# A change to a kernel

A Trainium2 kernel in raw Bass. Each change is traced through the code before it is run; then its result is given, and at the end why.

## The inputs

From the reference program:

~~~python
kernel_name = 'mk_early_fusion_d2_tok_img512_r4_1bf166'
~~~

The reference program's inputs, by name, type and shape:

~~~text
x: float32 [32, 3, 96, 96]
txt: float32 [32, 77, 128]
L0_tok_W_main: float32 [64, 768]
L0_tok_b_main: float32 [64]
L0_tok_W_sx: float32 [16, 768]
L0_tok_b_sx: float32 [16]
L0_tok_W_sy: float32 [16, 768]
L0_tok_b_sy: float32 [16]
L0_tok_ln_g: float32 [128]
L0_tok_ln_b: float32 [128]
L0_attn_qkv1_w: float32 [128, 384]
L0_attn_qkv2_w: float32 [128, 384]
L0_attn_proj_w: float32 [128, 128]
L0_attn_conv1_w: float32 [16, 6]
L0_attn_conv1_b: float32 [16]
L0_attn_conv2_w: float32 [4, 16]
L0_attn_conv2_b: float32 [4]
L0_attn_chain_logit: float32 []
L0_ffn_Wg: float32 [128, 8]
L0_ffn_W1: float32 [8, 128, 256]
L0_ffn_b1: float32 [8, 256]
L0_ffn_W2: float32 [8, 256, 128]
L0_ffn_b2: float32 [8, 128]
L1_attn_Wq: float32 [128, 128]
L1_attn_bq: float32 [128]
L1_attn_Wk: float32 [128, 128]
L1_attn_bk: float32 [128]
L1_attn_Wv: float32 [128, 128]
L1_attn_bv: float32 [128]
L1_attn_Wo: float32 [128, 128]
L1_attn_bo: float32 [128]
L1_attn_rel_k: float32 [137, 16]
L1_attn_rel_v: float32 [137, 16]
L1_ffn_router_w: float32 [128, 8]
L1_ffn_router_b: float32 [8]
L1_ffn_Wi: float32 [8, 128, 512]
L1_ffn_Wh: float32 [8, 128, 512]
L1_ffn_b: float32 [8, 512]
L1_ffn_Wo: float32 [8, 128, 128]
L1_ffn_bo: float32 [8, 128]
~~~

## The kernel

This version passes the check below. Parts that the changes do not touch are left out, as marked.

~~~python
from contextlib import ExitStack, contextmanager
import numpy as np
import concourse.bass as bass
from concourse import mybir
F32 = mybir.dt.float32
F16 = mybir.dt.float16
ALU = mybir.AluOpType
ACT = mybir.ActivationFunctionType
AX_X = mybir.AxisListType.X
B = 32
NT = 36
TX = 77
N = NT + TX
D = 128
H = 8
# ... lines 16 to 18 left out
HB = 4
# ... lines 20 to 22 left out
    def done(self, instruction):
        instruction.then_inc(self.sem, 1)
        self.n += 1
        self.engine.wait_ge(self.sem, self.base + self.n)
# ... lines 27 to 37 left out
    def sb(self, name, shape, dtype=F32):
        return self.ctx.enter_context(self.nc.sbuf_tensor(f"{self.name}_{name}", shape, dtype))
# ... lines 40 to 46 left out
def signal(engine, instruction, sem, count):
    instruction.then_inc(sem, 1)
    engine.wait_ge(sem, count)
# ... lines 50 to 69 left out
def norm_and_turn(nc, name, h, hT, ps, ident, eps, hn=None, gate=None, gate_in=None, gate_count=0):
    M, G, BY_ACT = 8, B // 8, 6
# ... lines 72 to 147 left out
def front(nc, h, hT, ps, ident, eps, dram, next_loads, w_chain, next_in):
    CW, M, G, PARTS = 14, 8, B // 8, 4
    COLS = M * NT
    with Phase(nc, "front") as ph:
        sb = ph.sb
# ... lines 153 to 165 left out
        with ph.block() as block:
# ... lines 167 to 185 left out
            def _(pe):
# ... lines 187 to 201 left out
                def turn_tokens(g):
                    pe.wait_ge(s["tokT_ready"], g + 1)
                    after(pe, s["tok_normed"], M * (g - 1))
                    for i in range(M):
                        tr = pe.transpose(ps[0:NT, 2 + 2 * (g % 2) + i // 4, i % 4 * D:(i % 4 + 1) * D],
                                          tokT[:, g % 2, i * NT:(i + 1) * NT], ident[:])
                    tr.then_inc(s["tok_turned"], 1)
                def turn_rows(g):
                    for half in range(2):
                        after(pe, s["hT_ready"], 2 * (g - 1) + half + 1)
                        for i in range(4 * half, 4 * half + 4):
                            pe.wait_ge(s["row_normed"], M * g + i + 1)
                            tr = pe.transpose(ps[:, 6 + half, i % 4 * N:(i % 4 + 1) * N], hn[:, g % 2, i, :], ident[0:N, 0:N])
# ... lines 215 to 318 left out
def logic_attention(nc, h, hT, ps, ident, eps, dram):
    W = H * N
    R, G, C = 16, 7, 6
    RING, SAVED = 8, 5
    UNITS, STEPS, PAIRS = 15, 8, 4
    HALF = HB * N
    PV, FIRST = N + DK, 6
    CA, CB, GA, X, Y = 0, 2, 4, 6, 7
    SCORED = (0, 2, 4, 6)
    maps = nc.dram_tensor("la_maps", (SAVED, N, C, W), F32, kind="Internal").ap()
    with Phase(nc, "la") as ph:
        sb = ph.sb
# ... lines 331 to 342 left out
        consts_in = ph.sem("consts_in")
# ... lines 344 to 346 left out
        P, PT = sb("P", [N, 2, 2, H, PV]), sb("PT", [N, 2, W])
# ... lines 348 to 354 left out
        T, ych, yT = sb("T", [N, D]), sb("ych", [128, 4, N]), sb("yT", [128, N])
        top, total, inv = sb("top", [N, 2, H]), sb("total", [N, 2 * H]), sb("inv", [N, 2 * H])
# ... lines 357 to 386 left out
        with ph.block() as block:
            @block.sync
            def _(sp):
                sp.wait_ge(s["zeroed"], 1)
                def maps_in(n, g):
                    at = G * n + g
# ... lines 393 to 478 left out
            def _(pe):
                def conv(c, g):
# ... lines 481 to 485 left out
                    for i in range(4 if g < G else 1):
# ... lines 487 to 492 left out
                        rows = slice(32 * i, 32 * i + 32)
# ... lines 494 to 510 left out
                def score(z, i, part):
# ... lines 512 to 522 left out
                    for t in range(2):
                        for bank in range(2):
                            j = 2 * part + bank
                            rows = slice(32 * j, 32 * j + 32)
# ... lines 527 to 530 left out
                def turn_softmax(f, i):
                    pe.wait_ge(s["P_ready"], 2 * f + i + 1)
                    after(pe, s["ln_ready"], 2 * f)
                    for hd in range(H):
                        tr = pe.transpose(ps[0:N, (CB, CA)[i] + hd // HB, col(hd % HB)], P[:, f % 2, i, hd, 0:N], ident[0:N, 0:N])
# ... lines 536 to 545 left out
                def left_product(f):
                    pe.wait_ge(s["PT2_out"], f + 1)
                    pe.wait_ge(s["V_ready"], f + 1)
                    for hd in range(H):
                        bank, at = (CA + hd // 3, hd % 3) if hd < FIRST else (X, hd - FIRST)
# ... lines 551 to 555 left out
                def turn_mix(e):
# ... lines 557 to 559 left out
                    for hd in range(H):
                        tr = pe.transpose(ps[0:N, GA + hd // HB, col(hd % HB)], mix[:, e % 2, col(hd)], ident[0:N, 0:N])
# ... lines 562 to 700 left out
            def _(dve):
# ... lines 702 to 725 left out
                def mixing(m, i):
                    A = mix[:, m % 2]
                    S1, S2, chain = S[:, m % 4, 0], S[:, m % 4, 1], Cr[:, m % 3]
                    if i == 1:
# ... lines 730 to 732 left out
                        done = dve.scalar_tensor_tensor(A, gate[:, 2], -0.5, gate[:, 0], ALU.mult, ALU.add)
                    elif i == 2:
                        dve.wait_ge(s["soft_ready"], m + 1)
                        done = dve.scalar_tensor_tensor(soft[:], gate[:, 1], 1.0, soft[:], ALU.add, ALU.mult)
                    elif i == 3:
                        done = dve.scalar_tensor_tensor(chain, gate[:, 3], 1.0, chain, ALU.add, ALU.mult)
                    elif i == 4:
                        dve.wait_ge(s["mix_step"], 5 * m + 3)
                        done = dve.scalar_tensor_tensor(A, A, 0.5, S2, ALU.add, ALU.mult)
                    elif i == 5:
                        dve.wait_ge(s["mix_step"], 5 * m + 4)
                        done = dve.scalar_tensor_tensor(A, S1, 2.0, A, ALU.mult, ALU.add)
                    done.then_inc(s["mix_step"], 1)
# ... lines 746 to 748 left out
                def mix_sum(m):
                    A = mix[:, m % 2]
# ... lines 751 to 753 left out
                    dve.tensor_reduce(mix_top[:], by_head(A), AX_X, ALU.max).then_inc(s["mix_top_step"], 1)
                def mix_shift(m):
                    A = by_head(mix[:, m % 2])
                    dve.wait_ge(s["mix_top_step"], 2 * m + 2)
                    dve.tensor_tensor(A, A, per_head(mix_top[:]), ALU.subtract).then_inc(s["mixed"], 1)
# ... lines 759 to 770 left out
                def mix_total_of(m):
# ... lines 772 to 774 left out
                    dve.reciprocal(mix_inv[:], mix_total[:]).then_inc(s["E_inv"], 1)
# ... lines 776 to 809 left out
                dve.wait_ge(consts_in, ALL_IN)
# ... lines 811 to 851 left out
def expert_choice(nc, h, hT, ps, ident, eps, dram):
    E, F, TOP, PLACES = 8, 256, 2 * N // 8, 32
    HALF, Q = B // 2, 4
    GROUPS = HALF // Q
    with Phase(nc, "ec") as ph:
        sb = ph.sb
# ... lines 858 to 862 left out
        consts_in, gate_in = ph.sem("consts_in"), ph.sem("gate_in")
        with ph.block() as block:
            @block.sync
            def _(sp):
                sp.dma_start(w_gate[:], dram["ec_w_gate"]).then_inc(gate_in, 16)
                sp.dma_start(place_no[:], dram["ec_place_no"].partition_broadcast(N)).then_inc(consts_in, 16)
                sp.dma_start(b1[:], dram["ec_b1"]).then_inc(consts_in, 16)
                sp.dma_start(w1[:], dram["ec_w1"]).then_inc(consts_in, 16)
                sp.dma_start(w2[:], dram["ec_w2"]).then_inc(consts_in, 16)
                sp.dma_start(b2[:].rearrange("p e d -> p (e d)"), dram["ec_b2"].partition_broadcast(128)).then_inc(consts_in, 16)
# ... lines 873 to 875 left out
        rows = sb("rows", [128, 2, N])
        left, best = sb("left", [128, 2, N]), sb("best", [128, 2, 4, 8])
# ... lines 878 to 887 left out
        wide = [N, B, E]
        def images(q):
            return slice(Q * q, Q * q + Q)
        with ph.block() as block:
            @block.tensor
            def _(pe):
                def gather(q):
                    pe.wait_ge(s["hot_ready"], q + 1)
# ... lines 896 to 900 left out
                def turn(q):
                    pe.wait_ge(s["weighted_ready"], q + 1)
                    after(pe, s["back_ready"], q)
                    for e in range(E):
                        tr = pe.transpose(ps[:, 2 + e // HB, e % HB * N:(e % HB + 1) * N],
                                          weighted[:, q % 2, e].rearrange("p i s -> p (i s)"), ident[0:N, 0:N])
                    tr.then_inc(s["turned"], 1)
# ... lines 908 to 915 left out
                def second(n):
                    pe.wait_ge(s["hid_ready"], 2 * n + 2)
                    after(pe, s["out_ready"], n - 1)
                    for g in range(GROUPS):
                        for c in range(2):
                            mm = pe.matmul(ps[:, 6 + n % 2, g * D:(g + 1) * D], hid[:, n % 2, c, images(g)].rearrange("p i s -> p (i s)"),
                                           w2[:, n % E, c, :], start=(c == 0), stop=(c == 1))
                    mm.then_inc(s["out_made"], 1)
# ... lines 924 to 936 left out
                pe.wait_ge(consts_in, 80)
                pe.wait_ge(s["gate_ready"], 1)
                for k in range(2):
                    tr = pe.transpose(ps[:, 1, k * N:(k + 1) * N], gate[:, k * HALF:(k + 1) * HALF, :].rearrange("p b e -> p (b e)"),
                                      ident[0:N, 0:N])
                tr.then_inc(s["rows_made"], 1)
                for k in range(2):
                    pe.wait_ge(s["chosen"], k + 1)
                    pe.transpose(ps[0:N, 6 + k, 0:128], rank[:, k, :], ident[:]).then_inc(s["turned_back"], 1)
# ... lines 946 to 962 left out
            def _(act):
# ... lines 964 to 975 left out
                act.activation(gate[:], gate[:], ACT.Exp).then_inc(s["raised"], 1)
# ... lines 977 to 984 left out
            def _(dve):
                steps = Steps(dve, s["dve_step"])
                def one_hot(q):
# ... lines 988 to 997 left out
                def take_back(q):
                    dve.wait_ge(s["turned"], q + 1)
                    dve.tensor_copy(back[:, q].rearrange("p (k e) n -> p k (e n)", k=2), ps[:, 2:4, 0:HB * N]).then_inc(s["back_ready"], 1)
                def take_result(n):
                    k, e = n // E, n % E
                    dve.wait_ge(s["out_made"], n + 1)
                    dve.tensor_tensor(result[:, GROUPS * k:GROUPS * (k + 1), e, :], ps[:, 6 + n % 2, :].rearrange("p (g d) -> p g d", d=D),
                                      b2[:, e, :].unsqueeze(1).broadcast_to([128, GROUPS, D]), ALU.add).then_inc(s["out_ready"], 1)
# ... lines 1006 to 1014 left out
                dve.tensor_tensor(gate[:].rearrange("p (k i) e -> p k i e", i=4), scores,
                                  by_bank.unsqueeze(3).broadcast_to([N, B // 4, 4, E]), ALU.subtract).then_inc(s["shifted"], 1)
# ... lines 1017 to 1023 left out
                for k in range(2):
# ... lines 1025 to 1038 left out
                    dve.tensor_tensor(rank[:, k, :], rank[:, k, :], above[:, k, :], ALU.mult).then_inc(s["chosen"], 1)
# ... lines 1040 to 1059 left out
def relative_attention(nc, h, hT, ps, ident, eps, dram):
# ... lines 1061 to 1066 left out
    HALVES = ((0, 16), (16, G4))
    Q4 = 4
    SETS = 3
    with Phase(nc, "ra") as ph:
        sb = ph.sb
# ... lines 1072 to 1077 left out
        rows = [(b_v, "ra_b_v"), (b_out, "ra_b_out")]
        ALL_IN = 16 * (len(loads) + len(rows))
        consts_in = ph.sem("consts_in")
        with ph.block() as block:
            @block.sync
            def _(sp):
                for tile, name in loads:
                    sp.dma_start(tile[:], dram[name]).then_inc(consts_in, 16)
                for tile, name in rows:
                    sp.dma_start(tile[:], dram[name].partition_broadcast(N)).then_inc(consts_in, 16)
# ... lines 1088 to 1092 left out
        top, total, inv = sb("top", [N, 2, H]), sb("total", [N, 2, H]), sb("inv", [N, 2, H])
# ... lines 1094 to 1099 left out
        pick = q_room[:, SEL_AT:SEL_AT + H * D].rearrange("p (h c) -> p h c", h=H)
# ... lines 1101 to 1112 left out
        with ph.block() as block:
            @block.sync
            def _(sp):
# ... lines 1116 to 1118 left out
                sp.dma_start(pick, dram["ra_pick"]).then_inc(s["tables_in"], 16)
            @block.gpsimd
            def _(pool):
                pool.wait_ge(consts_in, ALL_IN)
                pool.wait_ge(s["bias_set"], 1)
                pool.tensor_tensor(h[:], h[:], b_out[:].unsqueeze(1).broadcast_to([N, B, D]), ALU.add).then_inc(s["bias_added"], 1)
                for b in range(B):
                    pool.wait_ge(s["inv_ready"], b + 1)
                    zb = by_head(z[:, b % 4])
                    pool.tensor_tensor(zb, zb, inv[:, b % 2].unsqueeze(2).broadcast_to([N, H, N]), ALU.mult).then_inc(s["normed"], 1)
            @block.tensor
            def _(pe):
# ... lines 1131 to 1168 left out
                def turn(b):
                    pe.wait_ge(s["normed"], b + 1)
                    if b:
                        pe.wait_ge(s["weights_ready"], b)
                    for hd in range(H):
                        part, bank, t = hd // 4, hd // 2 % 2, hd % 2
                        place_of = 4 * bank + 2 * part + t
                        tr = pe.transpose(ps[0:N, 6 + hd // HB, hd % HB * N:(hd % HB + 1) * N],
                                          z[:, b % 4, place_of * N:(place_of + 1) * N], ident[0:N, 0:N])
                    tr.then_inc(s["turned"], 1)
                def far_values(v):
                    if v >= 4:
                        pe.wait_ge(s["y2_dve"] if v % 2 else s["y2_act"], (v - 4) // 2 + 1)
                    for g in range(2 * v, min(2 * v + 2, G4)):
                        for r in range(4):
                            at = 4 * g + r
# ... lines 1185 to 1188 left out
                def place(c):
                    lo, hi = HALVES[c]
# ... lines 1191 to 1220 left out
                pe.wait_ge(consts_in, ALL_IN)
# ... lines 1222 to 1257 left out
            def far_values_out(v):
                n = len(range(2 * v, min(2 * v + 2, G4)))
                lo = 2 * v % 16
                return y2[:, lo:lo + n, :], ps[:, v % 4, 0:n * 256].rearrange("p (g x) -> p g x", g=n)
            def placed(c, r):
                lo, hi = HALVES[c]
                at = range(4 * lo + r, min(4 * hi, N), 4)
                return y2T[:, at[0]:at[-1] + 1:4, :], ps[:, 4 + r, 0:len(at) * B].rearrange("p (g b) -> p g b", b=B)
            @block.scalar
            def _(act):
                act.wait_ge(consts_in, ALL_IN)
# ... lines 1269 to 1275 left out
                for u in range(CHUNKS):
                    act.wait_ge(s["far_made"], u + 1)
                    act.activation(*far_out(u, 0), ACT.Copy).then_inc(s["far_act"], 1)
                for b in range(B):
# ... lines 1280 to 1282 left out
                    if b >= 4:
                        act.wait_ge(s["turned"], b - 3)
                    for place_of in range(H):
                        bank, at = place_of // HB, place_of % HB * N
                        a = act.activation(z[:, b % 4, place_of * N:(place_of + 1) * N],
                                           ps[0:N, 2 * (b % SETS) + bank, at:at + N], ACT.Exp,
                                           bias=top[:, b % 2, place_of:place_of + 1],
                                           accum_out=total[:, b % 2, place_of:place_of + 1])
                    a.then_inc(s["raised"], 1)
                for v in range(0, 15, 2):
                    if v == 8:
                        act.wait_ge(s["pick_made"], 1)
                        for r in range(2):
                            a = act.activation(*placed(0, r), ACT.Copy)
                        a.then_inc(s["pick_act"], 1)
                    act.wait_ge(s["y2_made"], v + 1)
                    act.activation(*far_values_out(v), ACT.Copy).then_inc(s["y2_act"], 1)
                act.wait_ge(s["pick_made"], 2)
                for r in range(2):
                    a = act.activation(*placed(1, r), ACT.Copy)
                a.then_inc(s["pick_act"], 1)
            @block.vector
            def _(dve):
                def largest(b):
# ... lines 1307 to 1309 left out
                    dve.tensor_reduce(top[:, b % 2].rearrange("p (k s) -> p k s", k=2), x, AX_X, ALU.max, negate=True)\
                       .then_inc(s["top_ready"], 1)
                def invert(b):
                    dve.wait_ge(s["raised"], b + 1)
                    after(dve, s["normed"], b - 1)
                    dve.reciprocal(inv[:, b % 2], total[:, b % 2]).then_inc(s["inv_ready"], 1)
                def weights_out(b):
                    dve.wait_ge(s["turned"], b + 1)
                    dve.tensor_copy(weights[:, :, b, :].rearrange("k (c h) n -> k c h n", c=2),
                                    ps[0:N, 6:8, 0:HB * N].rearrange("p c (h n) -> p c h n", h=HB)).then_inc(s["weights_ready"], 1)
                def near_out(c):
# ... lines 1321 to 1327 left out
                    signal(dve, dve.scalar_tensor_tensor(y, x[0], half_mask[:, 0:1], far, ALU.mult, ALU.add), s["yT_half"], c + 1)
# ... lines 1329 to 1334 left out
                dve.wait_ge(consts_in, ALL_IN)
                dve.tensor_scalar(q_bias[:], q_scale[:], b_q[:], None, ALU.mult).then_inc(s["bias_set"], 1)
                for c in range(B // Q4):
# ... lines 1338 to 1340 left out
                    dve.tensor_tensor(V[:, Q4 * c:Q4 * c + Q4, :], ps[0:N, bank + 2, :].rearrange("p (b d) -> p b d", d=D),
                                      b_v[:].unsqueeze(1).broadcast_to([N, Q4, D]), ALU.add).then_inc(s["kv_ready"], 1)
# ... lines 1343 to 1345 left out
                for b in range(B + 3):
# ... lines 1347 to 1350 left out
                    if b >= 3:
                        weights_out(b - 3)
# ... lines 1353 to 1367 left out
                    if c + 1 < B // Q4:
                        near_out(c + 1)
                    add(c)
def lstm_experts(nc, h, hT, ps, ident, eps, dram, out):
    E, K, T = 8, 2, B
    C = K * N
# ... lines 1374 to 1379 stand in the diff
    with Phase(nc, "ls") as ph:
        sb = ph.sb
        w_in, w_rec = sb("w_in", [D, E, 4, D]), sb("w_rec", [D, E, 4, D])
        w_route, b_route, order = sb("w_route", [D, E]), sb("b_route", [N, E]), sb("order", [N, E])
        w_in_loaded, w_rec_loaded, route_in = ph.sem("w_in_loaded"), ph.sem("w_rec_loaded"), ph.sem("route_in")
        with ph.block() as block:
            @block.sync
            def _(sp):
                sp.dma_start(w_route[:], dram["ls_w_route"]).then_inc(route_in, 16)
                sp.dma_start(b_route[:], dram["ls_b_route"].partition_broadcast(N)).then_inc(route_in, 16)
                sp.dma_start(order[:], dram["ls_order"].partition_broadcast(N)).then_inc(route_in, 16)
                sp.dma_start(w_in[:], dram["ls_w_in"]).then_inc(w_in_loaded, 16)
                sp.dma_start(w_rec[:], dram["ls_w_rec"]).then_inc(w_rec_loaded, 16)
# ... lines 1393 to 1401 stand in the diff
        w_row = sb("w_row", [E * K, 2, N])
        w_in_parts, w_rec_parts = sb("w_in_parts", [D, 2, E, 4, D], F16), sb("w_rec_parts", [D, 2, E, 4, D], F16)
        hT_parts = sb("hT_parts", [D, T, 2, NP], F16)
        xm = sb("xm", [D, 2, E, K, 2, NP], F16)
        gates = sb("gates", [D, 2, 3, 2 * C])
        cells = sb("cells", [D, P, 2, 2 * C])
        prod = sb("prod", [D, 2, 2 * C])
# ... lines 1409 to 1431 stand in the diff
                                 m_dram[t * E * K:(t + 1) * E * K, :].rearrange("r n -> (r n)").partition_broadcast(D)
                                 ).then_inc(choices_in[k], 16)
# ... lines 1434 to 1439 stand in the diff
                    sp.dma_start(w_all[:, k].rearrange("p e c -> p (e c)"),
                                 w_dram[rows, :].rearrange("r n -> (r n)").partition_broadcast(D)).then_inc(weights_in[k], 16)
                    sp.dma_start(w_row[:, k], w_dram[rows, :]).then_inc(weights_in[k], 16)
                def result(t):
# ... lines 1444 to 1451 stand in the diff
                masks(2)
                for t in range(2, T):
                    if t + 1 < T:
# ... lines 1455 to 1460 stand in the diff
            @block.tensor
            def _(pe):
                def outputs(t):
                    pe.wait_ge(s["hc_ready"], P * (t + 1))
                    if t:
                        pe.wait_ge(s["y_added"], t)
# ... lines 1467 to 1485 stand in the diff
                            out_j = ps[:, n % 3 * 2 + j // 2, j % 2 * 256:j % 2 * 256 + C]
                            for w, x in PASSES:
                                mm = pe.matmul(out_j, w_in_parts[:, w, e, j, :], xm[:, t % 2, e, :, x, 0:N],
                                               start=((w, x) == PASSES[0]), stop=(t == 0 and (w, x) == PASSES[-1]))
# ... lines 1490 to 1501 stand in the diff
                                pe.wait_ge(weights_in[0], 32)
                            outputs(t - 1)
# ... lines 1504 to 1512 stand in the diff
                    return act.activation(dst, ps[:, n % 3 * 2 + j // 2, j % 2 * 256:j % 2 * 256 + C],
                                          ACT.Tanh if j == 3 else ACT.Sigmoid, bias=bias[:, e, j:j + 1])
                def cell_tanh(q):
                    act.wait_ge(s["cell_ready"], q + 1)
                    if q:
                        act.wait_ge(s["state_ready"], q)
                    act.activation(tc[:], cells[:, q % P, 1], ACT.Tanh).then_inc(s["tc_ready"], 1)
                def high_part(q):
# ... lines 1521 to 1537 stand in the diff
                        n = 2 * q + side
                        act.wait_ge(s["gates_made"], n + 1)
                        if side == 0 and q >= 2:
                            act.wait_ge(s["state_ready"], q - 1)
                        if side == 0 and q >= P:
                            act.wait_ge(s["products_ready"], q - P + 1)
                        for j in range(4):
                            g = gate(n, j)
                            if side == 1 and j == 1 and q:
                                high_part(q - 1)
# ... lines 1548 to 1561 stand in the diff
                    dve.tensor_tensor(xm[:, t % 2, pair].rearrange("p e k i n -> p (e k) i n"),
                                      hT_parts[:, t].unsqueeze(1).broadcast_to([D, 2 * K, 2, NP]),
                                      m_all[:, t % 2, pair].rearrange("p e k n -> p (e k) n").unsqueeze(2).broadcast_to([D, 2 * K, 2, NP]),
                                      ALU.mult).then_inc(s["xm_ready"], 1)
                def new_state(q):
                    dve.wait_ge(s["tc_ready"], q + 1)
# ... lines 1568 to 1580 left out
                def low_part(q):
                    p = q % P
                    dve.wait_ge(s["high_ready"], q + 1)
                    pair = [state_parts[:, i, 2 * p:2 * p + 2].rearrange("p e c -> p (e c)") for i in range(2)]
                    dve.tensor_tensor(pair[1], state[:], pair[0], ALU.subtract).then_inc(s["low_ready"], 1)
# ... lines 1586 to 1591 left out
                def new_cell(q):
                    p = q % P
                    dve.wait_ge(s["gates_ready"], 2 * q + 2)
                    if q:
                        dve.wait_ge(s["cell_ready"], q)
                    signal(dve, dve.tensor_tensor(prod[:], gates[:, q % 2, 0:2], cells[:, p], ALU.mult), s["products_ready"], q + 1)
                    if q >= P:
                        dve.wait_ge(s["tc_ready"], q - P + 1)
                    dve.tensor_tensor(cells[:, p, 1], prod[:, 0], prod[:, 1], ALU.add).then_inc(s["cell_ready"], 1)
# ... lines 1601 to 1653 stand in the diff
                new_state(q)
                weigh(q)
                low_part(q)
                choose(q)
                add_outputs(T - 1)
def build(nc, dram, out):
    with ExitStack() as ctx:
        def sb(name, shape):
            return ctx.enter_context(nc.sbuf_tensor(name, shape, F32))
        h = sb("h", [N, B, D])
        hT = sb("hT", [D, B, N])
        ident = sb("ident", [128, 128])
        eps = sb("eps", [128, 1])
        ps = ctx.enter_context(nc.psum_tensor("ps", [128, 8, BANK], F32))
        const_in = ctx.enter_context(nc.semaphore("const_in"))
        eps_set = ctx.enter_context(nc.semaphore("eps_set"))
        with nc.Block() as block:
            @block.sync
            def _(sp):
                sp.dma_start(ident[:], dram["ident"]).then_inc(const_in, 16)
# ... lines 1674 to 1678 left out
        logic_attention(nc, h, hT, ps, ident, eps, dram)
        expert_choice(nc, h, hT, ps, ident, eps, dram)
        relative_attention(nc, h, hT, ps, ident, eps, dram)
        lstm_experts(nc, h, hT, ps, ident, eps, dram, out)
def host_layout(a):
    P = {}
# ... lines 1685 to 1709 left out
    P["ident"] = np.eye(128, dtype=np.float32)
# ... lines 1711 to 1721 left out
    P["la_w1_rows"] = np.where(c8[:, None] < 6, a["L0_attn_conv1_w"].T[c8 % 6], 0).astype(np.float32)
    P["la_g_hot"] = (row[:, None] // 16 == np.arange(8).reshape(2, 4).T.reshape(-1)).astype(np.float32)
    P["la_w2_rows"] = a["L0_attn_conv2_w"].T[row % 16]
# ... lines 1725 to 1739 left out
    P["ra_rel_k"] = np.tile(a["L1_attn_rel_k"][place].T, (H, 1))
# ... lines 1741 to 1747 left out
    pick = np.zeros((4, 32, H, D), np.float32)
    for hd in range(H):
        pick[:, np.arange(DK), hd, hd * DK + np.arange(DK)] = 1.0
    P["ra_pick"] = pick.reshape(128, H, D)
# ... lines 1752 to 1770 left out
~~~

## The check

Each version is built for the chip and then run in the instruction-level simulator with its race detector on. The run must end, and the outputs must be finite and agree with the reference within bounds. A version can fail by a data race, a semaphore race, a deadlock, NaN or inf, wrong values, a read of memory that it has not written, or a refusal by the build. The simulator fills memory that was never written with NaN and refuses most reads of bytes that still belong to an earlier tile. The race detector takes semaphore waits and drains, with what follows from them, as order. Queue order serves between TensorE's matmuls and transposes, except in the row-tile case below; on another engine it does not order a compute instruction's write after an earlier compute instruction's read, whatever the distance. It also counts as data races, when nothing orders them, two engines on one PSUM bank and 32-partition quadrant, reads included; two matmuls from different row tiles of one tiling mode into one bank and quadrant; and two Pool instructions in which different Q7 cores both read or both write the same 16 partitions, the cores being counted from each operand's start partition. A wait on an engine's compute instruction covers its earlier compute instructions. Most reads of SBUF or PSUM bytes last written under another tensor's name are refused, padding included.

## Change 1, to the kernel above

~~~diff
--- before.py
+++ after.py
@@ -1374,6 +1374,8 @@
     P = E // 2
     NP = N + 1
     PASSES = ((0, 0), (0, 1), (1, 0))
+    M, SPREAD = 8, 4
+    PARTS_OF = ((0, 2), (2, 8), (8, 16), (16, 24), (24, 32))
     m_dram = nc.dram_tensor("ls_masks", (T * E * K, NP), F16, kind="Internal").ap()
     w_dram = nc.dram_tensor("ls_weights", (T * E * K, N), F32, kind="Internal").ap()
     halves = (slice(0, N - 1), slice(N - 1, N))
@@ -1393,9 +1395,10 @@
         norm_and_turn(nc, "ls_norm", h, hT, ps, ident, eps, gate=w_route, gate_in=route_in, gate_count=48)
         logit, pick = sb("logit", [N, T, E]), sb("pick", [N, T, E])
         best, late = sb("best", [N, K, T]), sb("late", [N, T])
-        ratio, weight = sb("ratio", [N, T]), sb("weight", [N, K, T])
+        gap, weight = sb("gap", [N, T]), sb("weight", [N, K, T])
         mask, wmask = sb("mask", [N, T, E, K]), sb("wmask", [N, T, E, K])
         turned_m, turned_w = sb("turned_m", [128, 4, NP], F16), sb("turned_w", [128, 4, N])
+        one_hot = sb("one_hot", [16, 16], F16)
         bias = sb("bias", [D, E, 4])
         w_out, b_out = sb("w_out", [D, E, D]), sb("b_out", [E * K, D])
         m_all, w_all = sb("m_all", [D, 2, E, K, NP], F16), sb("w_all", [D, 2, E, C])
@@ -1409,23 +1412,31 @@
         tc, state = sb("tc", [D, 2 * C]), sb("state", [D, 2 * C])
         state_parts = sb("state_parts", [D, 2, E, C], F16)
         wh, hc = sb("wh", [D, 2, K, N]), sb("hc", [D, E, N])
-        names = ("consts_in gap_ready ratio_ready masks_ready turned_made turned_ready turned_stored "
-                 "hT_high hT_low w_in_high w_in_low w_rec_high w_rec_low choices_in0 choices_in1 weights_in0 weights_in1 "
+        names = ("consts_in gap_ready second_ready masks_ready wmasks_ready m_turned w_turned m_ready w_ready m_stored w_stored spread "
+                 "hT_high hT_low w_in_high w_in_low w_rec_high w_rec_low hot_ready choices_in0 choices_in1 weights_in0 weights_in1 "
                  "zero_set xm_ready gates_made gates_ready products_ready cell_ready tc_ready state_ready high_ready low_ready "
                  "wh_ready hc_ready y_made y_added rows_out dve_step").split()
         s = {n: ph.sem(n) for n in names}
         choices_in, weights_in = ([s[f"{n}_in{k}"] for k in range(2)] for n in ("choices", "weights"))
-        wide = [N, T, E]
+        wide = [N, M, E]
+        by_part = hT_parts[:].rearrange("p t i n -> p i t n")
+        def steps_of(g):
+            return slice(M * g, M * g + M)
+        def pair_of(p):
+            return slice(2 * p, 2 * p + 2)
         with ph.block() as block:
             @block.sync
             def _(sp):
                 for tile, name in ((bias, "ls_bias"), (w_out, "ls_w_out"), (b_out, "ls_b_out")):
                     sp.dma_start(tile[:], dram[name]).then_inc(s["consts_in"], 16)
-                for i, (rows, turned) in enumerate(((m_dram, turned_m), (w_dram, turned_w))):
-                    sp.wait_ge(s["turned_ready"], i + 1)
-                    sp.dma_start(rows.rearrange("(k p) n -> p k n", p=128), turned[:]).then_inc(s["turned_stored"], 16)
+                def store(g):
+                    sp.wait_ge(s["m_ready"], g + 1)
+                    sp.dma_start(m_dram[128 * g:128 * g + 128, :], turned_m[:, g, :]).then_inc(s["m_stored"], 16)
+                    sp.wait_ge(s["w_ready"], g + 1)
+                    sp.dma_start(w_dram[128 * g:128 * g + 128, :], turned_w[:, g, :]).then_inc(s["w_stored"], 16)
                 def masks(t):
                     k = t % 2
+                    sp.wait_ge(s["m_stored"], 16 * (t // M + 1))
                     if t >= 2:
                         sp.wait_ge(s["xm_ready"], P * (t - 1))
                     sp.dma_start(m_all[:, k].rearrange("p e k n -> p (e k n)"),
@@ -1434,6 +1445,7 @@
                 def weights(t):
                     k = t % 2
                     rows = slice(t * E * K, (t + 1) * E * K)
+                    sp.wait_ge(s["w_stored"], 16 * (t // M + 1))
                     if t >= 2:
                         sp.wait_ge(s["wh_ready"], P * (t - 1))
                         sp.wait_ge(s["y_made"], t - 1)
@@ -1444,8 +1456,7 @@
                     sp.wait_ge(s["y_added"], t + 1)
                     for part in halves:
                         sp.dma_start(out[t, part], h[part, t, :]).then_inc(s["rows_out"], 16)
-                sp.wait_ge(s["turned_stored"], 32)
-                masks(0)
+                store(0)
                 masks(1)
                 weights(0)
                 weights(1)
@@ -1455,6 +1466,8 @@
                         masks(t + 1)
                     weights(t)
                     result(t - 2)
+                    if 3 <= t <= 5:
+                        store(t - 2)
                 result(T - 2)
                 result(T - 1)
                 sp.wait_ge(s["rows_out"], 32 * T)
@@ -1467,19 +1480,31 @@
                     for e in range(E):
                         pe.matmul(ps[0:N, 7, 0:D], hc[:, e], w_out[:, e, :], start=(e == 0), stop=False)
                     pe.matmul(ps[0:N, 7, 0:D], w_row[:, t % 2], b_out[:], start=False, stop=True).then_inc(s["y_made"], 1)
-                for i, m in enumerate((mask, wmask)):
-                    pe.wait_ge(s["masks_ready"], i + 1)
-                    for k in range(4):
-                        tr = pe.transpose(ps[:, i, k * N:(k + 1) * N], m[:, 8 * k:8 * k + 8].rearrange("p t e k -> p (t e k)"),
-                                          ident[0:N, 0:N])
-                    tr.then_inc(s["turned_made"], 1)
-                pe.wait_ge(s["turned_ready"], 2)
-                pe.wait_ge(s["w_in_low"], 1)
+                def turn(g, at, m, made):
+                    tr = pe.transpose(ps[:, 6, at:at + N], m[:, steps_of(g)].rearrange("p t e k -> p (t e k)"), ident[0:N, 0:N])
+                    tr.then_inc(made, 1)
+                def turn_masks(g):
+                    pe.wait_ge(s["masks_ready"], g + 1)
+                    turn(g, 0, mask, s["m_turned"])
+                def turn_weights(g):
+                    pe.wait_ge(s["wmasks_ready"], g + 1)
+                    turn(g, 256, wmask, s["w_turned"])
+                turn_masks(0)
+                pe.wait_ge(s["m_ready"], 1)
+                pe.wait_ge(s["hot_ready"], 1)
+                for p in range(P):
+                    for i in range(2 * K):
+                        r = 2 * K * p + i
+                        mm = pe.matmul(ps[:, SPREAD + p, i * N:(i + 1) * N], one_hot[:, r:r + 1].broadcast_to([E * K, D]),
+                                       turned_m[0:E * K, 0, 0:N], start=True, stop=True)
+                    mm.then_inc(s["spread"], 1)
                 for t in range(T):
                     for e in range(E):
                         n = E * t + e
                         if e % 2 == 0:
                             pe.wait_ge(s["xm_ready"], P * t + e // 2 + 1)
+                            if t == 0:
+                                pe.wait_ge(s["w_in_low"], e // 2 + 1)
                         if n >= 3:
                             pe.wait_ge(s["gates_ready"], n - 2)
                         for j in range(4):
@@ -1490,12 +1515,17 @@
                             if t:
                                 if j == 0:
                                     pe.wait_ge(s["low_ready"], P * (t - 1) + e // 2 + 1)
-                                    if t == 1 and e == 0:
-                                        pe.wait_ge(s["w_rec_low"], 1)
+                                    if t == 1 and e % 2 == 0:
+                                        pe.wait_ge(s["w_rec_low"], e // 2 + 1)
                                 for w, x in PASSES:
                                     mm = pe.matmul(out_j, w_rec_parts[:, w, e, j, :], state_parts[:, x, e], start=False,
                                                    stop=((w, x) == PASSES[-1]))
                         mm.then_inc(s["gates_made"], 1)
+                        if t == 0 and e == 6:
+                            turn_weights(0)
+                        if 2 <= t <= 4 and e == 1:
+                            turn_masks(t - 1)
+                            turn_weights(t - 1)
                         if e == 3 and t:
                             if t == 1:
                                 pe.wait_ge(s["consts_in"], 48)
@@ -1504,9 +1534,18 @@
                 outputs(T - 1)
             @block.scalar
             def _(act):
-                def turn(i, dst):
-                    act.wait_ge(s["turned_made"], i + 1)
-                    act.activation(dst, ps[:, i, 0:4 * N].rearrange("p (k n) -> p k n", k=4), ACT.Copy).then_inc(s["turned_ready"], 1)
+                def masks_out(g):
+                    act.wait_ge(s["m_turned"], g + 1)
+                    act.activation(turned_m[:, g, 0:N], ps[:, 6, 0:N], ACT.Copy).then_inc(s["m_ready"], 1)
+                def weights_out(g):
+                    act.wait_ge(s["w_turned"], g + 1)
+                    act.activation(turned_w[:, g, :], ps[:, 6, 256:256 + N], ACT.Copy).then_inc(s["w_ready"], 1)
+                def second(g):
+                    act.wait_ge(s["gap_ready"], g + 1)
+                    act.activation(weight[:, 1, steps_of(g)], gap[:, steps_of(g)], ACT.Sigmoid).then_inc(s["second_ready"], 1)
+                def hT_high(c):
+                    lo, hi = PARTS_OF[c]
+                    act.activation(by_part[:, 0, lo:hi, 0:N], hT[:, lo:hi, :], ACT.Copy).then_inc(s["hT_high"], 1)
                 def gate(n, j):
                     e, slot, side = n % E, n // 2 % 2, slice(n % 2 * C, (n % 2 + 1) * C)
                     dst = cells[:, e // 2, 0, side] if j == 3 else gates[:, slot, j, side]
@@ -1521,17 +1560,18 @@
                     act.wait_ge(s["state_ready"], q + 1)
                     act.activation(state_parts[:, 0, q % P * 2:q % P * 2 + 2].rearrange("p e c -> p (e c)"), state[:],
                                    ACT.Copy).then_inc(s["high_ready"], 1)
-                by_part = hT_parts[:].rearrange("p t i n -> p i t n")
-                act.activation(by_part[:, 0, :, 0:N], hT[:], ACT.Copy).then_inc(s["hT_high"], 1)
+                hT_high(0)
                 act.wait_ge(w_in_loaded, 16)
-                act.activation(w_in_parts[:, 0], w_in[:], ACT.Copy).then_inc(s["w_in_high"], 1)
+                for p in range(P):
+                    act.activation(w_in_parts[:, 0, pair_of(p)], w_in[:, pair_of(p)], ACT.Copy).then_inc(s["w_in_high"], 1)
+                    if p == 1:
+                        act.wait_ge(s["zero_set"], 1)
+                        masks_out(0)
+                second(0)
                 act.wait_ge(w_rec_loaded, 16)
-                act.activation(w_rec_parts[:, 0], w_rec[:], ACT.Copy).then_inc(s["w_rec_high"], 1)
-                act.wait_ge(s["gap_ready"], 1)
-                act.activation(ratio[:], ratio[:], ACT.Exp).then_inc(s["ratio_ready"], 1)
-                act.wait_ge(s["zero_set"], 1)
-                turn(0, turned_m[:, :, 0:N])
-                turn(1, turned_w[:])
+                for p in range(P):
+                    act.activation(w_rec_parts[:, 0, pair_of(p)], w_rec[:, pair_of(p)], ACT.Copy).then_inc(s["w_rec_high"], 1)
+                hT_high(1)
                 act.wait_ge(s["consts_in"], 48)
                 for q in range(P * T):
                     for side in range(2):
@@ -1548,14 +1588,29 @@
                         g.then_inc(s["gates_ready"], 1)
                         if side == 0 and q:
                             cell_tanh(q - 1)
+                    t, p = q // P, q % P
+                    if t == 0 and p == 3:
+                        weights_out(0)
+                    if 1 <= t <= 3 and p == 0:
+                        hT_high(t + 1)
+                    if 1 <= t <= 3 and p == 2:
+                        second(t)
+                    if 2 <= t <= 4 and p == 1:
+                        masks_out(t - 1)
+                        weights_out(t - 1)
                 cell_tanh(P * T - 1)
                 high_part(P * T - 1)
             @block.vector
             def _(dve):
                 steps = Steps(dve, s["dve_step"])
+                def spread_inputs(p):
+                    dve.wait_ge(s["spread"], p + 1)
+                    x = xm[:, 0, pair_of(p), :, :, 0:N].rearrange("p e k i n -> p (e k) i n")
+                    m = ps[:, SPREAD + p, 0:2 * C].rearrange("p (r n) -> p r n", n=N)
+                    dve.tensor_tensor(x, hT_parts[:, 0, :, 0:N].unsqueeze(1).broadcast_to([D, 2 * K, 2, N]),
+                                      m.unsqueeze(2).broadcast_to([D, 2 * K, 2, N]), ALU.mult).then_inc(s["xm_ready"], 1)
                 def mask_inputs(t, p):
-                    q = P * t + p
-                    dve.wait_ge(choices_in[t % 2], 16 * (t // 2 + 1))
+                    dve.wait_ge(choices_in[t % 2], 16 * ((t + 1) // 2))
                     if t >= 2:
                         dve.wait_ge(s["gates_made"], E * (t - 2) + 2 * p + 2)
                     pair = slice(2 * p, 2 * p + 2)
@@ -1601,53 +1656,85 @@
                 def add_outputs(t):
                     dve.wait_ge(s["y_made"], t + 1)
                     dve.tensor_tensor(h[:, t, :], ps[0:N, 7, 0:D], h[:, t, :], ALU.add).then_inc(s["y_added"], 1)
-                signal(dve, dve.memset(turned_m[:, :, N:NP], 0.0), s["zero_set"], 1)
-                signal(dve, dve.memset(hT_parts[:, :, :, N:NP], 0.0), s["zero_set"], 2)
-                by_part = hT_parts[:].rearrange("p t i n -> p i t n")
+                def choice(g, k):
+                    at = steps_of(g)
+                    top = best[:, k, at]
+                    chosen = mask[:, at, :, k]
+                    steps.done(dve.tensor_reduce(top, logit[:, at], AX_X, ALU.max))
+                    steps.done(dve.tensor_tensor(pick[:, at], logit[:, at], top.unsqueeze(2).broadcast_to(wide), ALU.is_equal))
+                    steps.done(dve.tensor_tensor(pick[:, at], pick[:, at], order[:].unsqueeze(1).broadcast_to(wide), ALU.mult))
+                    steps.done(dve.tensor_reduce(late[:, at], pick[:, at], AX_X, ALU.max))
+                    picked = dve.tensor_tensor(chosen, pick[:, at], late[:, at].unsqueeze(2).broadcast_to(wide), ALU.is_equal)
+                    if k == 1:
+                        signal(dve, picked, s["masks_ready"], g + 1)
+                        dve.tensor_tensor(gap[:, at], best[:, 1, at], best[:, 0, at], ALU.subtract).then_inc(s["gap_ready"], 1)
+                    else:
+                        steps.done(picked)
+                        steps.done(dve.tensor_scalar(pick[:, at], chosen, -1e38, None, ALU.mult))
+                        steps.done(dve.tensor_tensor(logit[:, at], logit[:, at], pick[:, at], ALU.add))
+                def weigh_choices(g):
+                    at = steps_of(g)
+                    dve.wait_ge(s["second_ready"], g + 1)
+                    steps.done(dve.tensor_scalar(weight[:, 0, at], weight[:, 1, at], -1.0, 1.0, ALU.mult, ALU.add))
+                    for k in range(K):
+                        w = dve.tensor_tensor(wmask[:, at, :, k], mask[:, at, :, k], weight[:, k, at].unsqueeze(2).broadcast_to(wide),
+                                              ALU.mult)
+                    w.then_inc(s["wmasks_ready"], 1)
+                def hT_low(c):
+                    lo, hi = PARTS_OF[c]
+                    dve.wait_ge(s["hT_high"], c + 1)
+                    signal(dve, dve.tensor_tensor(by_part[:, 1, lo:hi, 0:N], hT[:, lo:hi, :], by_part[:, 0, lo:hi, 0:N], ALU.subtract),
+                           s["hT_low"], c + 1)
+                def w_in_low(p):
+                    dve.wait_ge(s["w_in_high"], p + 1)
+                    dve.tensor_tensor(w_in_parts[:, 1, pair_of(p)], w_in[:, pair_of(p)], w_in_parts[:, 0, pair_of(p)], ALU.subtract)\
+                       .then_inc(s["w_in_low"], 1)
+                def w_rec_low(p):
+                    dve.wait_ge(s["w_rec_high"], p + 1)
+                    dve.tensor_tensor(w_rec_parts[:, 1, pair_of(p)], w_rec[:, pair_of(p)], w_rec_parts[:, 0, pair_of(p)], ALU.subtract)\
+                       .then_inc(s["w_rec_low"], 1)
                 dve.wait_ge(route_in, 48)
                 steps.done(dve.tensor_tensor(logit[:].rearrange("p (k i) e -> p k i e", i=4), scores_of(ps),
                                              b_route[:].unsqueeze(1).unsqueeze(1).broadcast_to([N, T // 4, 4, E]), ALU.add))
-                for k in range(K):
-                    chosen = mask[:, :, :, k]
-                    steps.done(dve.tensor_reduce(best[:, k, :], logit[:], AX_X, ALU.max))
-                    steps.done(dve.tensor_tensor(pick[:], logit[:], best[:, k, :].unsqueeze(2).broadcast_to(wide), ALU.is_equal))
-                    steps.done(dve.tensor_tensor(pick[:], pick[:], order[:].unsqueeze(1).broadcast_to(wide), ALU.mult))
-                    steps.done(dve.tensor_reduce(late[:], pick[:], AX_X, ALU.max))
-                    picked = dve.tensor_tensor(chosen, pick[:], late[:].unsqueeze(2).broadcast_to(wide), ALU.is_equal)
-                    if k == 1:
-                        signal(dve, picked, s["masks_ready"], 1)
-                    else:
-                        steps.done(picked)
-                        steps.done(dve.tensor_scalar(pick[:], chosen, -1e38, None, ALU.mult))
-                        steps.done(dve.tensor_tensor(logit[:], logit[:], pick[:], ALU.add))
-                signal(dve, dve.tensor_tensor(ratio[:], best[:, 1, :], best[:, 0, :], ALU.subtract), s["gap_ready"], 1)
-                dve.wait_ge(s["hT_high"], 1)
-                signal(dve, dve.tensor_tensor(by_part[:, 1, :, 0:N], hT[:], by_part[:, 0, :, 0:N], ALU.subtract), s["hT_low"], 1)
-                dve.wait_ge(s["ratio_ready"], 1)
-                steps.done(dve.tensor_scalar(late[:], ratio[:], 1.0, None, ALU.add))
-                steps.done(dve.reciprocal(weight[:, 0, :], late[:]))
-                steps.done(dve.tensor_tensor(weight[:, 1, :], ratio[:], weight[:, 0, :], ALU.mult))
-                for k in range(K):
-                    w = dve.tensor_tensor(wmask[:, :, :, k], mask[:, :, :, k], weight[:, k, :].unsqueeze(2).broadcast_to(wide), ALU.mult)
-                    if k == 1:
-                        w.then_inc(s["masks_ready"], 1)
-                dve.wait_ge(s["w_in_high"], 1)
-                dve.tensor_tensor(w_in_parts[:, 1], w_in[:], w_in_parts[:, 0], ALU.subtract).then_inc(s["w_in_low"], 1)
+                dve.tensor_copy(one_hot[:], ident[0:E * K, 0:E * K]).then_inc(s["hot_ready"], 1)
+                signal(dve, dve.memset(turned_m[:, :, N:NP], 0.0), s["zero_set"], 1)
+                choice(0, 0)
+                choice(0, 1)
+                signal(dve, dve.memset(hT_parts[:, :, :, N:NP], 0.0), s["zero_set"], 2)
+                hT_low(0)
+                w_in_low(0)
+                for p in range(P):
+                    spread_inputs(p)
+                    if p + 1 < P:
+                        w_in_low(p + 1)
+                weigh_choices(0)
                 signal(dve, dve.memset(cells[:, :, 1], 0.0), s["zero_set"], 3)
-                for p in range(P):
-                    mask_inputs(0, p)
-                dve.wait_ge(s["w_rec_high"], 1)
-                dve.tensor_tensor(w_rec_parts[:, 1], w_rec[:], w_rec_parts[:, 0], ALU.subtract).then_inc(s["w_rec_low"], 1)
                 for q in range(P * T):
                     if q:
                         new_state(q - 1)
-                    if q // P + 1 < T:
-                        mask_inputs(q // P + 1, q % P)
+                    t, p = q // P, q % P
+                    if 0 < t < T - 1:
+                        mask_inputs(t + 1, p)
                     if q:
+                        low_part(q - 1)
                         weigh(q - 1)
-                        low_part(q - 1)
                         choose(q - 1)
                     new_cell(q)
+                    if t == 0:
+                        w_rec_low(p)
+                        if p >= 2:
+                            mask_inputs(1, 2 * p - 4)
+                            mask_inputs(1, 2 * p - 3)
+                        if p == 3:
+                            hT_low(1)
+                    if 1 <= t <= 3:
+                        if p == 0:
+                            choice(t, 0)
+                        if p == 1:
+                            choice(t, 1)
+                            hT_low(t + 1)
+                        if p == 3:
+                            weigh_choices(t)
                     if q % P == 3 and q >= P:
                         add_outputs(q // P - 1)
                 q = P * T - 1
~~~

### Trace

1. Hunks in order.
- Constants `M, SPREAD = 8, 4` and `PARTS_OF` (five time ranges).
- `ratio` becomes `gap`; new `one_hot` [16,16] F16.
- The semaphore names are split; `wide` becomes [N, 8, E].
- SP: the two whole stores become `store(g)`; `masks` and `weights` wait `m_stored` / `w_stored`; `masks(0)` is dropped; `store(1..3)` run at t=3..5.
- PE: `turn_masks` / `turn_weights` in bank 6, spread matmuls in banks 4..7, w_in and w_rec waits per pair.
- ACT: `masks_out`, `weights_out`, `second`, `hT_high(c)`, with w_in and w_rec copies per pair.
- DVE: `spread_inputs`, `choice`, `weigh_choices`, per-part low halves, `low_part` before `weigh`, `mask_inputs(1, ..)` placed in step 0, and a new wait count for `choices_in`.

2. Spread operands. The stationary is `one_hot[:, r:r+1].broadcast_to([E * K, D])`, 16x128 F16; the moving one is `turned_m[0:E * K, 0, 0:N]`, 16x113 F16. The output is [128,113] fp32 in bank 4+p at columns i*113, ending at 452 of 512. For p=3, i=3, r is 15, inside 16. Row r of group 0 is (t=0, e, k) with r=2e+k, which matches pair p as rows 4p..4p+3. Writers: `one_hot` by the DVE copy (`hot_ready`), `turned_m` by `masks_out(0)` (`m_ready`). Both are waited for. Each matmul is a closed group, so clearing the bank's bits harms no open sum.

3. Does bank 6 or bank 4 collide? `turn_masks(0)` writes bank 6, ACT reads it, and PE waits `m_ready` 1 before spreading. DVE reads banks 4..7 in `spread_inputs`. Gate tile n=2 reuses banks 4 and 5, and PE first waits `xm_ready` 2, so spreads 0 and 1 have been consumed. `turn_weights(0)` comes after e=6, where `xm_ready` 4 was required, so DVE has left bank 6. Bank 7 is next used by `outputs(0)`, later still. No conflict here.

4. Is the unwritten column N of `xm` slot 0 read? `spread_inputs` writes 0:N and PE reads `x, 0:N`. It is not read. The zero column of `turned_m` is set before `zero_set` 1, which ACT waits for before `masks_out(0)`, and SP's store waits `m_ready`.

5. Prologue progress. DVE: logit, one_hot, memset, choice(0,0), choice(0,1), giving `masks_ready` 1 and `gap_ready` 1. ACT: hT_high(0), w_in pairs 0 and 1, then masks_out(0) with `m_turned` 1 from PE. PE spreads. DVE: hT_low(0), w_in_low(0), spread_inputs(0), and so on. `second(0)` follows w_in pair 3 and meets `gap_ready` 1. `weigh_choices(0)` runs and `wmasks_ready` becomes 1. ACT then does the w_rec copies, hT_high(1), and `consts_in` 48. Nothing sticks up to here.

6. SP in the meantime. After the constants it runs `store(0)`: it waits `m_ready` 1, stores, then stands at `sp.wait_ge(s["w_ready"], g + 1)`. Only after that do `masks(1)`, `weights(0)` and `weights(1)` issue. Who gives `w_ready` 1? `weights_out(0)` on ACT, at `if t == 0 and p == 3`, after both sides of q=3. Question: can ACT finish q=3 while `masks(1)` and `weights(0)` are not yet issued?

7. What ACT needs.
- q=1: side 0 runs `cell_tanh(0)`, needing `cell_ready` 1 from `new_cell(0)`. Side 1 at j=1 runs `high_part(0)`, needing `state_ready` 1.
- q=2: side 0 runs `cell_tanh(1)`, needing `cell_ready` 2. Side 1 runs `high_part(1)`, needing `state_ready` 2.
- q=3: side 0 runs `cell_tanh(2)`, needing `cell_ready` 3. Side 1 runs `high_part(2)`, needing `state_ready` 3.
Each stands before `weights_out(0)`. DVE gives `state_ready` 3 in `new_state(2)`, the first item of its own q=3.

8. What DVE does before q=3. At q=2, t=0, p=2: new_state(1), low_part(1), weigh(1), choose(1), new_cell(2), w_rec_low(2). Then `if p >= 2: mask_inputs(1, 2 * p - 4)`, that is mask_inputs(1, 0). Its first line is `dve.wait_ge(choices_in[t % 2], 16 * ((t + 1) // 2))`, which is choices_in[1] >= 16. The only increment comes from `masks(1)`, with k=1; `masks(3)` is far later. `masks(1)` stands after `store(0)` on SP.

9. The cycle:
- DVE at q=2 waits choices_in[1] 16, given by SP `masks(1)`.
- SP waits `w_ready` 1 inside `store(0)`, given by ACT `weights_out(0)` after q=3.
- ACT at q=3 side 1 waits `state_ready` 3, given by DVE `new_state(2)` after `mask_inputs(1, 0)`.
ScalarE and VectorE queues are strict FIFO, as the Trainium skill's PSUM page states, and the waits stand in program order. So no later instruction can jump ahead.

10. Could PE break it? PE reaches e=6: n=6 needs `gates_ready` 4, given in ACT's q=1. So `w_turned` 1 can arrive, but that only supplies the input of `weights_out(0)`; ACT still has to reach that call. No other instruction increments `w_ready`.

11. A probably earlier stop. At q=1, DVE runs `weigh(0)` before `new_cell(1)`. Its body is left out. The product for step 0 needs `w_all` slot 0, loaded by `weights(0)` behind the same `store(0)`. If it waits `weights_in[0]`, `cell_ready` stays 1 and ACT stops at `cell_tanh(1)`. The cycle of step 9 does not depend on this unseen line.

12. Remaining places, briefly. `mask_inputs(t)` counts: slot 1 has t=1 at 16 and t=3 at 32, slot 0 has t=2 at 16, agreeing with the dropped `masks(0)`. `choice(1..3)` touch disjoint time ranges. `store(1)` at SP t=3 precedes `masks(8)`. `hT_high(t + 1)` finishes its part before the steps that need it. None of these is reached.

13. Weighing. The PSUM reuse and the spread close. The circular wait among SP, ACT and DVE depends on no timing and is met in step 0 of the LSTM on every schedule. No race was found ahead of it. The forecast is a hang.

Verdict before the run: it deadlocks (chance of passing: 3 in 100).

### Result

The version deadlocked.

~~~text
DeadlockException: Deadlock detected!
simulate(): machine quiescent with 5 timeline(s) still parked — deadlock:
  Core 0: DVE waits for SP, SP waits for ACT, ACT waits for DVE.
  Core 0: DVE is stuck at I-30234 (EventSemaphore, just before kernel.py:1634): ls_weights_in0 (Sem126) is 0 and must be >= 32. SP I-20522 (DMACopy, kernel.py:1452) would add 16, but comes 2 instructions after I-20518, where SP is stuck; 31 more instructions would add to it.
  Core 0: SP is stuck at I-20518 (DMACopy, kernel.py:1436): ls_w_ready (Sem113) is 0 and must be >= 1. ACT I-28027 (Activation, kernel.py:1542) would add 1, but comes 19 instructions after I-28001, where ACT is stuck; 3 more instructions would add to it.
  Core 0: ACT is stuck at I-28001 (EventSemaphore, just before kernel.py:1558): ls_cell_ready (Sem133) is 1 and must be >= 2. DVE I-30242 (TensorTensor, kernel.py:1655) would add 1, but comes 5 instructions after I-30234, where DVE is stuck; 126 more instructions would add to it.
  Core 0: PL is stuck at I-33325 (EventSemaphore, just before kernel.py:35): barrier_Pool_Activation_PE_DVE_SP_gather (Sem96) is 0 and must be >= 4. ACT I-33316 (Drain, just after kernel.py:1561) would add 1, but comes 1524 instructions after I-28001, where ACT is stuck; 7 more instructions would add to it.
  Core 0: PE is stuck at I-21010 (EventSemaphore, just before kernel.py:1513): ls_xm_ready (Sem129) is 4 and must be >= 5. DVE I-30266 (TensorTensor, kernel.py:1617) would add 1, but comes 18 instructions after I-30234, where DVE is stuck; 123 more instructions would add to it.
~~~

## Trying a fix

Step 11 foresaw this stop: DVE needs `ls_weights_in0` 32, SP needs `ls_w_ready` 1, ACT needs `ls_cell_ready` 2. `weights_out(0)` must precede `cell_tanh(1)`, so p == 1. Two later places are changed too: bank 6 shared by `turn_weights` and `masks_out`, and the stores on `m_stored` and `w_stored`.

~~~diff
--- before.py
+++ after.py
@@ -1431,4 +1431,7 @@
                     sp.dma_start(tile[:], dram[name]).then_inc(s["consts_in"], 16)
                 def store(g):
+                    if g:
+                        sp.wait_ge(s["m_stored"], 16 * g)
+                        sp.wait_ge(s["w_stored"], 16 * g)
                     sp.wait_ge(s["m_ready"], g + 1)
                     sp.dma_start(m_dram[128 * g:128 * g + 128, :], turned_m[:, g, :]).then_inc(s["m_stored"], 16)
@@ -1590,5 +1593,5 @@
                             cell_tanh(q - 1)
                     t, p = q // P, q % P
-                    if t == 0 and p == 3:
+                    if t == 0 and p == 1:
                         weights_out(0)
                     if 1 <= t <= 3 and p == 0:
@@ -1597,6 +1600,6 @@
                         second(t)
                     if 2 <= t <= 4 and p == 1:
+                        weights_out(t - 1)
                         masks_out(t - 1)
-                        weights_out(t - 1)
                 cell_tanh(P * T - 1)
                 high_part(P * T - 1)
~~~

After q=1 ACT has given `gates_ready` 4, which lets PE pass n=6 and turn the weights, so SP can load before DVE needs them. Waiting for `w_turned` first keeps both PE writes ahead of ACT's reads, and each store follows its predecessor's increments. The chief risk is `low_part` before `weigh`: the left-out waits on `state` may have relied on the old order. Chance of passing: 72 in 100.

The patched version passed the check.

The patched version passed, so the cycle is gone; it was not run on a chip. Neither other hunk was tested alone. "SP can load before DVE needs them" is not assured: `weights(0)` follows ACT's q=1, so DVE may wait at `weigh(0)`. The risk about `state` guessed at left-out lines. Splitting `store(0)` around `masks(1)` would free only the masks.

## Why change 1 failed

The deciding rule comes from the code: each engine's stream meets its waits in program order, so a signal cannot stand behind a wait that depends on it. Before the change, ACT copied both turned tiles ahead of the gate loop, so SP's stores depended on no LSTM step. A chip would be harmed too: the Trainium skill's page on debugging hangs gives an unsatisfiable set of semaphore waits as a cause of hangs.

The trace in hindsight. The forecast of a hang was right. Step 6 decided it, with SP held at `w_ready` behind `weights_out(0)`.

Step 9 is false on where DVE stops: "DVE at q=2 waits choices_in[1] 16". The message shows DVE in q=1, at `ls_weights_in0`. It is also false on "ACT at q=3 side 1 waits `state_ready` 3": ACT stopped in q=2, at `cell_ready`. The cycle of step 9 would hold if DVE passed q=1; that was not run.

Step 11 named the real stop, but rested on the left-out body of `weigh`; the message confirms it. PE's wait for `xm_ready` 5, at t=1, confirms that e=6 was passed, as step 10 allowed. Step 10 is false in "No other instruction increments `w_ready`": `weights_out(1)` to `weights_out(3)` do too, but they come later on ACT.

Step 3 treats bank 6 only for group 0. For groups 1 to 3, `masks_out` waits for `m_turned` alone, but ACT's waits for `gates_made` just before it count matmuls that PE issues after `turn_weights`. Step 12 orders `store(1)` before `masks(8)`.

To carry over. When loads stand behind a store on one DMA-issuing queue, trace where the store's ready signal is produced, and check that its producer does not first need a result that depends on those loads.
